# A change to a kernel

A Trainium2 kernel in raw Bass. Each change is traced through the code before it is run; then its result is given, and at the end why.

## The inputs

The reference program's inputs, by name, type and shape:

~~~text
L0_attn_x: float32 [32, 256, 128]
L0_attn_wq: float32 [128, 1024]
L0_attn_wk_down: float32 [128, 64]
L0_attn_wv_down: float32 [128, 64]
L0_attn_wk_up: float32 [32, 128]
L0_attn_wv_up: float32 [32, 128]
L0_attn_wo: float32 [1024, 128]
L0_ffn_switch_w: float32 [128, 8]
L0_ffn_switch_b: float32 [8]
L0_ffn_w1: float32 [8, 128, 512]
L0_ffn_b1: float32 [8, 512]
L0_ffn_w2: float32 [8, 512, 128]
L0_ffn_b2: float32 [8, 128]
L1_attn_w_qkv: float32 [384, 128]
L1_attn_w_out: float32 [128, 128]
L1_attn_b_out: float32 [128]
L1_ffn_w_gate: int32 [384, 128]
L1_ffn_w_up: int32 [384, 128]
L1_ffn_w_down: int32 [128, 384]
L2_attn_ln_gamma: float32 [128]
L2_attn_ln_beta: float32 [128]
L2_attn_W_in: float32 [128, 512]
L2_attn_b_in: float32 [512]
L2_attn_conv_w: float32 [256, 3]
L2_attn_conv_b: float32 [256]
L2_attn_W_delta: float32 [256, 256]
L2_attn_b_delta: float32 [256]
L2_attn_W_out: float32 [256, 128]
L2_attn_b_out: float32 [128]
L2_ffn_W1: float32 [8, 512, 128]
L2_ffn_b1: float32 [8, 512]
L2_ffn_W2: float32 [8, 128, 512]
L2_ffn_b2: float32 [8, 128]
L3_attn_w_in: float32 [256, 128]
L3_attn_b_in: float32 [256]
L3_attn_w_a: float32 [128, 1, 32]
L3_attn_b_a: float32 [128]
L3_attn_w_b: float32 [128, 1, 32]
L3_attn_b_b: float32 [128]
L3_attn_w_out: float32 [128, 256]
L3_attn_b_out: float32 [128]
L3_ffn_wqkv: float32 [2, 128, 1536]
L3_ffn_q_scale: float32 [2, 64]
L3_ffn_k_scale: float32 [2, 64]
L3_ffn_wo: float32 [2, 512, 128]
L3_ffn_ln_g: float32 [2, 128]
L3_ffn_ln_b: float32 [2, 128]
L3_ffn_w1: float32 [2, 128, 682]
L3_ffn_b1: float32 [2, 682]
L3_ffn_w2: float32 [2, 341, 128]
L3_ffn_b2: float32 [2, 128]
~~~

## The kernel

This version passes the check below. Parts that the changes do not touch are left out, as marked.

~~~python
from contextlib import ExitStack
import numpy as np
import concourse.bass as bass
from concourse import mybir
F32 = mybir.dt.float32
I32 = mybir.dt.int32
ALU = mybir.AluOpType
ACT = mybir.ActivationFunctionType
AX = mybir.AxisListType
P = 128
B, T = 32, 256
N = B * T
C = 512
ROUNDS = N // (2 * C)
PAIRS = B // 2
# ... lines 16 to 18 left out
HEADS, N_KV, LAT = 8, 2, 32
# ... lines 20 to 22 left out
TAPS3, DEPTH, DH, WINDOW, HID3 = 32, 2, 64, 64, 341
QKV = 3 * HEADS * DH
BLK = 32
class Step:
    def __init__(self, sem, by):
        self.sem, self.by, self.base, self.per = sem, by, by * PRIME, 0
        self.inc = (sem, by)
    def at(self, i, n=0):
# ... lines 31 to 41 stand in the diff
            STEPS[name].per = 0
STEPS = {}
NUMBER = []
COMPUTE = [
    "mean", "centered", "squared", "variance", "deviation", "logged", "scaled", "normed", "copied",
# ... lines 47 to 53 left out
def cols(i, u, width, parts=2):
    return bass.ds(i * (parts * width) + u * width, width)
def build(nc, a, out):
    ctx = ExitStack()
    with ctx:
        def keep(name, shape, dt=F32):
            return ctx.enter_context(nc.sbuf_tensor(name, shape, dt))
        STEPS.clear()
        NUMBER.clear()
        for n in COMPUTE:
            STEPS[n] = Step(ctx.enter_context(nc.semaphore(n)), 1)
        for n in MOVES:
# ... lines 66 to 72 stand in the diff
            "causal": keep("causal", [P, 2, T]),
            "band": keep("band", [P, 2, T]),
            "eps": keep("eps", [P, 1]),
            "half": keep("minus_half", [P, 16]),
        }
        ps = ctx.enter_context(nc.psum_tensor("banks", [P, 8, C], F32))
# ... lines 79 to 97 left out
def on_chip(nc, mem):
    NUMBER.append(len(NUMBER))
    return lambda name, *shape, dt=F32: mem.enter_context(nc.sbuf_tensor(f"{name}_{NUMBER[-1]}", list(shape), dt))
def bank(ps, n, *shape):
    size = int(np.prod(shape))
    v = ps[:, n, 0:size]
    if len(shape) == 1:
        return v
    names = "abc"[:len(shape)]
    return v.rearrange(f"p ({' '.join(names)}) -> p {' '.join(names)}", **dict(zip(names[1:], shape[1:])))
def start(nc, m, a):
    S = STEPS
    with nc.Block() as block:
        @block.sync
        def _(sp):
            for step in S.values():
                sp.sem_inc(step.sem, step.base)
        @block.gpsimd
# ... lines 116 to 121 stand in the diff
            pool.memset(m["band"][:], 0.0).then_inc(S["g1"].sem, 1)
            pool.wait_ge(S["g1"].sem, PRIME + 2)
            pool.affine_select(out=m["ident"][:], in_=m["ident"][:], compare_op=ALU.not_equal, fill=1.0,
                               base=0, pattern=[[-1, P]], channel_multiplier=1)
            for qb in range(2):
                pool.affine_select(out=m["causal"][:, qb, :], in_=m["causal"][:, qb, :], compare_op=ALU.is_ge,
                                   fill=NEG, base=qb * P, pattern=[[-1, T]], channel_multiplier=1)
                last = pool.affine_select(out=m["band"][:, qb, :], in_=m["band"][:, qb, :], compare_op=ALU.is_ge,
                                          fill=NEG, base=qb * P, pattern=[[-1, T]], channel_multiplier=1)
            last.then_inc(S["g1"].sem, 1)
# ... lines 132 to 137 left out
def load(nc, pairs):
    S = STEPS
    with nc.Block() as block:
        @block.sync
        def _(sp):
            for dst, src in pairs:
                sp.dma_start(dst, src).then_inc(S["loaded"].sem, 16)
            sp.wait_ge(S["loaded"].sem, S["loaded"].base + 16 * len(pairs))
# ... lines 146 to 149 left out
    S = STEPS
# ... lines 151 to 153 left out
        with Stage(R, silu=2, weighed=2, added=2), nc.Block() as block:
# ... lines 155 to 159 left out
                        act.wait_ge(S["first"].sem, PRIME)
# ... lines 161 to 171 left out
                        sp.wait_ge(S["first"].sem, PRIME)
# ... lines 173 to 175 left out
    S = STEPS
# ... lines 177 to 181 left out
def layer_norm(nc, ps, m, src, dst, affine=None, shifted=False):
    S, W = STEPS, 4
    R = N // (W * C)
    with ExitStack() as mem:
        buf = on_chip(nc, mem)
        xc, sq, sd = buf("ln_xc", P, W, C), buf("ln_sq", P, W, C), buf("ln_sd", P, W, C)
# ... lines 188 to 195 left out
        with Stage(R, mean=W, centered=W, squared=W, variance=W, logged=W, deviation=W, scaled=W, normed=W,
# ... lines 197 to 200 left out
                    pool.memset(hs[:], 0.0).then_inc(S["first"].sem, 1)
                    pool.wait_ge(S["first"].sem, S["first"].base + 1)
# ... lines 203 to 220 left out
            def _(act):
                act.preload_act_table_set("natural_log_exp_and_others")
                with act.Fori(0, R) as i:
                    for u in range(W):
                        act.wait_ge(*S["centered"].at(i, u))
                        act.wait_ge(*S["variance"].at(i, u - W))
                        act.activation(sq[:, u], xc[:, u], ACT.Square).then_inc(*S["squared"].inc)
                    for u in range(W):
# ... lines 229 to 233 left out
                        act.activation(sd[:, u], sd[:, u], ACT.Exp, scale=-0.5).then_inc(*S["deviation"].inc)
            @block.vector
            def _(dve):
                with dve.Fori(0, R) as i:
                    for u in range(W):
                        dve.wait_ge(*S["mean"].at(i, u))
                        dve.wait_ge(*S["normed"].at(i, u - W))
                        if shifted:
                            dve.wait_ge(*S["copied"].at(i, u))
                        dve.tensor_tensor(xc[:, u], source(i, u), ps[:, u, :], ALU.subtract)\
                            .then_inc(*S["centered"].inc)
                    for u in range(W):
                        dve.wait_ge(*S["deviation"].at(i, u))
                        if affine:
                            dve.tensor_tensor(xc[:, u], xc[:, u], sd[:, u], ALU.mult).then_inc(*S["scaled"].inc)
                            dve.wait_ge(*S["scaled"].at(i, u))
                            dve.tensor_scalar(dst[:, cols(i, u, C, W)], xc[:, u], gb[:, 0:1], gb[:, 1:2], ALU.mult,
                                              ALU.add).then_inc(*S["normed"].inc)
                        else:
                            dve.tensor_tensor(dst[:, cols(i, u, C, W)], xc[:, u], sd[:, u], ALU.mult)\
                                .then_inc(*S["normed"].inc)
        skip(affine is None, R, "scaled", W)
        skip(not shifted, R, "copied", W)
        if shifted:
            S["first"].base += 1
# ... lines 259 to 278 stand in the diff
        self.ps, self.m, self.mask, self.scale, self.dv, self.k_tile, self.v_at = ps, m, mask, scale, dv, k_tile, v_at
# ... lines 280 to 289 stand in the diff
        self.o = buf("attended_tok", P, 2, HEADS * dv)
    def pe_step(self, pe, i, t, ready):
        S, ps = STEPS, self.ps
        if t < 16:
            u, qb, par, pp = UNITS[t]
            rows, nk = slice(64 * par, 64 * par + 64), P * (qb + 1)
            if t % 8 == 0:
                for what in ready(i, u):
                    pe.wait_ge(*what)
            pe.wait_ge(*S["masked"].at(i, t - 2))
            for a, tile, head in heads_of(pp, par):
# ... lines 301 to 307 stand in the diff
            pe.wait_ge(*S["turned_sb"].at(i, n - 2))
# ... lines 309 to 317 stand in the diff
            if n % 4 == 0:
                pe.wait_ge(*S["attended"].at(i, n // 4 - 2))
            for a, tile, head in heads_of(pp, par):
                at = self.v_at(head)
                for kb in range(qb + 1):
                    mm = pe.matmul(ps[:, 4 + qb, head * self.dv:(head + 1) * self.dv],
                                   self.pt[:, n % 2, (2 * a + kb) * P:(2 * a + kb + 1) * P],
                                   self.v[:, u, kb, at:at + self.dv], start=(kb == 0), stop=(kb == qb))
            mm.then_inc(*S["mixed"].inc)
    def act_step(self, act, i, t):
        S, ps = STEPS, self.ps
        if t < 16:
# ... lines 330 to 344 stand in the diff
            act.wait_ge(*S["mixed"].at(i, n - 2))
            nk = P * (qb + 1)
            act.activation(self.pt[:, n % 2].rearrange("p (a k) -> p a k", a=2)[:, :, 0:nk],
# ... lines 348 to 354 stand in the diff
            dve.reciprocal(self.rs[:, u, qb], self.sums[:, u, qb]).then_inc(*S["rowsum"].inc)
            dve.wait_ge(*S["rowsum"].at(i, n // 4))
            dve.wait_ge(*S["projected"].at(*self.o_read(i, n // 4)))
            dve.tensor_tensor(self.o[:, qb].rearrange("p (h d) -> p h d", h=HEADS),
# ... lines 359 to 375 stand in the diff
    with ExitStack() as mem:
        buf = on_chip(nc, mem)
        wqt, wkut, wvut, wo = buf("wqt", P, HEADS, P), buf("wkut", P, LAT), buf("wvut", P, LAT), buf("wo0", P, HEADS, P)
        wkd, wvd = buf("wkd", P, N_KV * LAT), buf("wvd", P, N_KV * LAT)
        wq, wk, wv = buf("wq_lat", P, HEADS, 64), buf("wk_lat", P, N_KV, 2, 64), buf("wo_lat", P, 2, P)
        xf, ot = buf("xf", P, 2, T), buf("ot", P, 2, 2, T)
        core = Core(nc, ps, m, mem, m["causal"], float(P) ** -0.5, LAT, lambda tile: tile // 2,
# ... lines 383 to 386 left out
        with Stage(1, prep=1, prep_sb=2), nc.Block() as block:
# ... lines 388 to 396 left out
            def _(dve):
                dve.memset(wq[:], 0.0)
                dve.memset(wk[:], 0.0).then_inc(*S["prep_sb"].inc)
                dve.wait_ge(*S["prep_sb"].at(0, 0))
                dve.wait_ge(*S["prep"].at(0, 0))
                dve.tensor_copy(wq[:, :, 0:LAT], bank(ps, 0, HEADS, LAT))
                dve.tensor_copy(wv[:], bank(ps, 1, 2, P))
# ... lines 404 to 451 stand in the diff
                last = dve.tensor_copy(core.kt[:, u].rearrange("p a t -> p (a t)"), src)
            elif k == 3:
                last = dve.tensor_copy(core.v[:, u].rearrange("p a t -> p (a t)"), src[:, 0:P])
            elif k == 4:
                last = dve.tensor_copy(ot[:, u].rearrange("p a t -> p (a t)"), src)
# ... lines 457 to 499 stand in the diff
    with ExitStack() as mem:
        buf = on_chip(nc, mem)
        w1, w2 = buf("w1e", P, EXPERTS, FF0), buf("w2e", P, EXPERTS, FT, P)
        b1, b2 = buf("b1e", P, EXPERTS, FT), buf("b2e", EXPERTS, P)
# ... lines 504 to 507 left out
        xf, lg, ex, r1 = buf("xf", P, 2, C), buf("lg", P, 2, 4, 8), buf("ex", P, 2, 4, 8), buf("r1", P, 2, 4, 4)
# ... lines 509 to 515 left out
        with Stage(R, copied=2, projected=2, prep=2, prep_sb=2, v1=2, v2=2, v3=2, v4=2, v5=2, v6=2, v7=2, v8=2,
# ... lines 517 to 519 left out
            def _(pool):
                pool.iota(rank_i[:], pattern=[[-1, EXPERTS]], base=EXPERTS, channel_multiplier=0)
                pool.memset(pick[:], 0.0).then_inc(S["g5"].sem, 1)
                pool.wait_ge(S["g5"].sem, S["g5"].base + 1)
# ... lines 524 to 526 left out
                with pool.Fori(0, R) as i:
                    for u in range(2):
                        pool.wait_ge(*S["m3"].at(i, HID * (u + 1) - 1 - 2 * HID))
                        pool.wait_ge(S["first"].sem, PRIME)
                        pool.tensor_copy(xf[:, u], m["xn"][:, cols(i, u, C)]).then_inc(*S["copied"].inc)
            @block.tensor
            def _(pe):
                pe.wait_ge(S["g5"].sem, S["g5"].base + 2)
# ... lines 535 to 635 left out
    S = STEPS
    with ExitStack() as mem:
        buf = on_chip(nc, mem)
        wq, wout, bout, blocks = buf("wqkv1", P, 3 * P), buf("wout1", P, P), buf("bout1", P, 1), buf("blocks", P, P)
        xf, ks, kx, kp = buf("xf", P, 2, T), buf("k_min", P, 2, 2, P), buf("k_exp", P, 2, 2, P), buf("k_phi", P, 2, 2, P)
        va = buf("v_one", P, 2, 2, P + 1)
        qs, qx, qp = buf("q_min", P, 2, T), buf("q_exp", P, 2, T), buf("q_phi", P, 2, T)
        kv, kd = buf("kv_heads", P, 2, P), buf("k_heads", P, 2, P)
        z, y = buf("z_inv", P, 2, T), buf("y1", P, 2, T)
        load(nc, [(wq[:], a["L1_attn_w_qkv"]), (wout[:], a["L1_attn_w_out"]), (bout[:], column(a["L1_attn_b_out"]))])
        with Stage(PAIRS, copied=2, projected=2, m1=2, m2=2, m3=2, m4=2, v1=2, v2=2, v3=2, v4=2, v5=2, v6=2, v7=2,
                   v8=2, a1=2, a2=2, a3=2, a4=2), nc.Block() as block:
# ... lines 648 to 663 left out
                        pool.wait_ge(S["first"].sem, PRIME)
                        pool.tensor_copy(xf[:, u], m["xn"][:, cols(i, u, T)]).then_inc(*S["copied"].inc)
# ... lines 666 to 712 left out
                        act.wait_ge(S["first"].sem, PRIME)
# ... lines 714 to 722 left out
                        dve.tensor_scalar(ks[:, u], k_ps, 0.0, None, ALU.min).then_inc(*S["v1"].inc)
# ... lines 724 to 751 left out
def integer_ffn(nc, ps, m, a):
    S, R = STEPS, ROUNDS
    FT = HID1 // P
    with ExitStack() as mem:
        buf = on_chip(nc, mem)
        raw = buf("raw", P, 3, HID1, dt=I32)
# ... lines 758 to 762 left out
        with Stage(R, up=2 * FT, act_a=2 * FT, gated=2 * FT, m1=2 * FT, silu=2, weighed=2, added=2), nc.Block() as block:
# ... lines 764 to 810 left out
    S, R = STEPS, ROUNDS
    IT = INNER // P
    with ExitStack() as mem:
        buf = on_chip(nc, mem)
# ... lines 815 to 932 left out
    S = STEPS
# ... lines 934 to 936 left out
        buf = on_chip(nc, mem)
# ... lines 938 to 941 left out
        with Stage(R, fetched0=4, fetched1=4, m1=2, v1=2, m2=4, silu=4, weighed=4, added=4), nc.Block() as block:
# ... lines 943 to 954 left out
                            sp.wait_ge(S["first"].sem, PRIME)
# ... lines 956 to 990 left out
                        dve.tensor_copy(wc[:, u], ps[:, u, 0:P]).then_inc(*S["v1"].inc)
# ... lines 992 to 998 left out
def conv_mixer(nc, ps, m, a):
    S = STEPS
    SEQS, K = 8, T // BLK
    R = B // SEQS
    SETS, CS = 4, 8
    with ExitStack() as mem:
        buf = on_chip(nc, mem)
# ... lines 1006 to 1022 left out
        W = 3 * BLK
# ... lines 1024 to 1032 left out
        with Stage(R, m1=8, a1=8, v1=8, m2=8, v2=8, a2=4, v3=4, v4=8, m3=4, a3=4), nc.Block() as block:
# ... lines 1034 to 1070 left out
                        act.wait_ge(S["first"].sem, PRIME)
# ... lines 1072 to 1074 left out
            def _(dve):
                with dve.Fori(0, R) as i:
                    for z in range(8):
                        dve.wait_ge(*S["a1"].at(i, z))
                        seqs = zt[:, z % 2, :, z // 2 * 2:z // 2 * 2 + 2, 1:K + 1]
                        dve.transpose(seqs.rearrange("p c b k -> p b k c"),
                                      zb[:, z % 2].rearrange("p (b k t) -> p b k t", b=2, k=K)[:, :, :, ::-1])\
                            .then_inc(*S["v1"].inc)
                    for g in range(SETS):
                        for q in range(2):
# ... lines 1085 to 1087 left out
                            dve.tensor_tensor(cc[:, g % 2, q].rearrange("p (c n) -> p c n", c=CS),
                                              bank(ps, 2 + n % 4, CS, SEQS * K),
                                              bt[:, q, g * CS:(g + 1) * CS].unsqueeze(2)
                                              .to_broadcast([P, CS, SEQS * K]), ALU.add).then_inc(*S["v2"].inc)
                        dve.wait_ge(*S["a2"].at(i, g))
                        for q in range(2):
                            last = dve.tensor_tensor(zt[:, q, g * CS:(g + 1) * CS, :, 1:K + 1],
# ... lines 1095 to 1097 left out
                        last.then_inc(*S["v3"].inc)
# ... lines 1099 to 1105 left out
def local_attention(nc, ps, m, a, layer):
    S = STEPS
    QW = HEADS * DH
    with ExitStack() as mem:
        buf = on_chip(nc, mem)
        wqkv, wo = buf("wqkv3", P, QKV), buf("wo3", P, 4, P)
        rope, tab, qks = buf("rope", P, 2, 4, DH), buf("rope_scaled", P, 2, 4, DH), buf("qk_scale", P, 2, DH)
        hf, qk, sq = buf("hf", P, 2, 1, T), buf("qk_raw", P, 2, 2 * QW), buf("qk_sq", P, 2 * QW)
        st, tw, ot = buf("qk_rot", P, 2, 2 * QW), buf("qk_cross", P, 2, 2 * QW), buf("ot", P, 4, T)
        ss, rn = buf("sumsq", P, 2, 16), buf("rnorm", P, 2, 16)
        core = Core(nc, ps, m, mem, m["band"], 8.0, DH, lambda tile: tile, lambda head: head * DH)
# ... lines 1117 to 1127 stand in the diff
        def freed(i, n):
            x = order[n]
            name, mine = ("freed_act", by_act) if x in by_act else ("freed_dve", by_dve)
            return S[name].at(i, mine.index(x) - (len(mine) if n < 0 else 0))
        core.o_read = lambda i, w: (i, at["ot", w - 2] if w >= 2 else at["ot", w + 2] - len(order))
        def pe_event(pe, i, x):
            kind, r = x
            e = at[x]
            o = ps[:, 6 + e % 2]
# ... lines 1137 to 1148 stand in the diff
            elif kind == "ot":
                pe.wait_ge(*S["attended"].at(i, r))
# ... lines 1151 to 1157 stand in the diff
        def dve_event(dve, i, x):
            kind, r = x
            src = ps[:, 6 + at[x] % 2]
# ... lines 1161 to 1167 stand in the diff
                last = dve.tensor_copy(ot[:, :, r % 2 * P:(r % 2 + 1) * P], bank(ps, 6 + at[x] % 2, 4, P))
            else:
# ... lines 1170 to 1184 stand in the diff
                pool.memset(hf[:], 0.0).then_inc(S["g5"].sem, 1)
                for tb in range(2):
                    for w in range(2):
                        pool.tensor_tensor(tab[:, tb, 2 * w], rope[:, tb, 2 * w], qks[:, w], ALU.mult)
                        last = pool.tensor_tensor(
                            tab[:, tb, 2 * w + 1].rearrange("p (a d) -> p a d", a=2),
                            rope[:, tb, 2 * w + 1].rearrange("p (a d) -> p a d", a=2),
# ... lines 1192 to 1287 stand in the diff
    FT = 3
    with ExitStack() as mem:
        buf = on_chip(nc, mem)
        w1, w2, b1, b2 = buf("w1t", P, 2, FT, P), buf("w2t", P, FT, P), buf("b1t", P, 2, FT), buf("b2t", P, 1)
        gg, hd = buf("gelu_g", P, 2, C), buf("hid3", P, 2, C)
        load(nc, [(w1[:], a["L3_ffn_w1"][layer]), (w2[:], a["L3_ffn_w2"][layer].rearrange("(f p) d -> p f d", p=P)),
                  (b1[:], a["L3_ffn_b1"][layer]), (b2[:], column(a["L3_ffn_b2"][layer]))])
        with Stage(R, up=2 * FT, act_a=2 * FT, gated=2 * FT, m1=2 * FT, added=2), nc.Block() as block:
# ... lines 1296 to 1315 left out
            def _(act):
                with act.Fori(0, R) as i:
                    for h in range(2 * FT):
                        act.wait_ge(*S["up"].at(i, h))
                        act.wait_ge(*S["gated"].at(i, h - 2))
                        act.activation(gg[:, h % 2], ps[:, 2 * (h % 2) + 1, :], ACT.Gelu,
                                       bias=b1[:, 1, h % FT:h % FT + 1]).then_inc(*S["act_a"].inc)
# ... lines 1323 to 1336 left out
    half = np.arange(0, DH, 2, dtype=np.float32)
    t = np.arange(T, dtype=np.float32)
    freqs = t[:, None] * (1.0 / 10000.0 ** (half / DH))[None, :].astype(np.float32)
    base = (half + 0.4 * DH) / (1.4 * DH)
    scale = base[None, :] ** ((t - T // 2) / float(WINDOW // 2))[:, None]
    freqs, scale = np.concatenate([freqs, freqs], -1), np.concatenate([scale, scale], -1)
# ... lines 1343 to 1380 left out
~~~

## The check

Each version is built for the chip and then run in the instruction-level simulator with its race detector on. The run must end, and the outputs must be finite and agree with the reference within bounds. A version can fail by a data race, a semaphore race, a deadlock, NaN or inf, wrong values, a read of memory that it has not written, or a refusal by the build. The simulator fills memory that was never written with NaN and refuses most reads of bytes that still belong to an earlier tile.

## Change 1, to the kernel above

~~~diff
--- before.py
+++ after.py
@@ -31,11 +31,12 @@
         first = self.base + (n + 1) * self.by
         return (self.sem, i * (self.per * self.by) + first)
 class Stage:
-    def __init__(self, rounds, **per):
-        self.rounds, self.per = rounds, per
+    def __init__(self, rounds, early=(), **per):
+        self.rounds, self.early, self.per = rounds, early, per
     def __enter__(self):
         for name, per in self.per.items():
             STEPS[name].per = per
+            STEPS[name].base += (name in self.early) * per * STEPS[name].by
     def __exit__(self, *_):
         for name, per in self.per.items():
             STEPS[name].base += self.rounds * per * STEPS[name].by
@@ -66,7 +67,7 @@
             STEPS[n] = Step(ctx.enter_context(nc.semaphore(n)), 16)
         m = {
             "x": keep("x_res", [P, N]),
-            "xn": keep("xn", [P, N]),
+            "xn": keep("xn", [P, N + T]),
             "s": keep("s_branch", [P, N]),
             "ident": keep("ident", [P, P]),
             "mean": keep("mean_matrix", [P, P]),
@@ -116,6 +117,7 @@
         def _(pool):
             pool.memset(m["ident"][:], 0.0).then_inc(S["g1"].sem, 1)
             pool.memset(m["mean"][:], 1.0 / P)
+            pool.memset(m["xn"][:, N:], 0.0)
             pool.memset(m["eps"][:], EPS)
             pool.memset(m["half"][:], -0.5)
             pool.memset(m["causal"][:], 0.0)
@@ -259,20 +261,35 @@
 def skip(unused, rounds, name, per):
     if unused:
         STEPS[name].base -= rounds * per * STEPS[name].by
-def shift_in(pool, dst, src, i, u, width, free, parts=2):
+def shift_in(pool, dst, src, i, u, width, free, parts=2, first=None):
     S = STEPS
     seqs = width // T
     pool.wait_ge(*free)
     pool.wait_ge(S["first"].sem, PRIME)
     for b in range(seqs):
-        at = i * (parts * width) + u * width + b * T
+        at = (i * (parts * width) + u * width if first is None else first) + b * T
         pool.tensor_copy(dst[0:64, b, :], src[0:64, bass.ds(at, T)])
         last = pool.tensor_copy(dst[64:128, b, 1:T], src[64:128, bass.ds(at, T - 1)])
     last.then_inc(*S["copied"].inc)
 UNITS = [(u, qb, par, pp) for u in range(2) for qb in range(2) for par in range(2) for pp in range(2)]
-TAIL = 6
+TURN, MIX = 2, 3
+STEPS_T = 22
 def heads_of(pp, par):
     return [(a, 2 * pp + a, 2 * (2 * pp + a) + par) for a in range(2)]
+def pass_over(eng, name, n, count):
+    if count:
+        eng.wait_ge(*STEPS[name].at(-1, n - 1))
+        eng.sem_inc(STEPS[name].sem, count)
+def first_ones(eng, name, events, made, make):
+    skipped = 0
+    for n, x in enumerate(events):
+        if made(x):
+            pass_over(eng, name, n - skipped, skipped)
+            skipped = 0
+            make(x)
+        else:
+            skipped += 1
+    pass_over(eng, name, len(events) - skipped, skipped)
 class Core:
     def __init__(self, nc, ps, m, mem, mask, scale, dv, k_tile, v_at):
         buf = on_chip(nc, mem)
@@ -280,10 +297,9 @@
         self.tiles = 4 if dv == DH else 2
         self.qt = buf("qt", P, 2, 4, T)
         self.kt = buf("kt", P, 2, self.tiles, T)
-        self.v = buf("v_tok", P, 2, 2, self.tiles * 2 * DH if dv == DH else N_KV * LAT)
-        self.sm = buf("masked_scores", P, 2, 2, T)
-        self.pr = buf("probs", P, 2, 2, T)
-        self.nm = buf("minus_max", P, 2, 2)
+        self.v = buf("v_tok", P, 2, 2, HEADS * DH if dv == DH else N_KV * LAT)
+        self.pr = buf("probs", P, 4, 2, T)
+        self.nm = buf("minus_max", P, 4, 2)
         self.pt = buf("probs_t", P, 2, C)
         self.sums = buf("row_sums", P, 2, 2, HEADS)
         self.rs = buf("inv_sums", P, 2, 2, HEADS)
@@ -301,7 +317,7 @@
                 mm = pe.matmul(ps[:, t % 2, a * T:a * T + nk], self.qt[rows, u, tile, qb * P:(qb + 1) * P],
                                self.kt[rows, u, self.k_tile(tile), 0:nk], start=True, stop=True)
             mm.then_inc(*S["scores"].inc)
-        n = t - 1
+        n = t - TURN
         if 0 <= n < 16:
             u, qb, par, pp = UNITS[n]
             pe.wait_ge(*S["exps"].at(i, n))
@@ -309,9 +325,9 @@
             for a in range(2):
                 for kb in range(qb + 1):
                     mm = pe.transpose(ps[:, 2 + n % 2, (2 * a + kb) * P:(2 * a + kb + 1) * P],
-                                      self.pr[:, n % 2, a, kb * P:(kb + 1) * P], self.m["ident"][:])
+                                      self.pr[:, n % 4, a, kb * P:(kb + 1) * P], self.m["ident"][:])
             mm.then_inc(*S["turned"].inc)
-        n = t - 2
+        n = t - MIX
         if 0 <= n < 16:
             u, qb, par, pp = UNITS[n]
             pe.wait_ge(*S["turned_sb"].at(i, n))
@@ -330,15 +346,14 @@
             u, qb, par, pp = UNITS[t]
             nk = P * (qb + 1)
             act.wait_ge(*S["rowmax"].at(i, t))
-            act.wait_ge(*S["turned"].at(i, t - 2))
             if t % 4 == 0:
                 act.wait_ge(*S["attended"].at(i, t // 4 - 4))
             for a, tile, head in heads_of(pp, par):
-                last = act.activation(self.pr[:, t % 2, a, 0:nk], self.sm[:, t % 2, a, 0:nk], ACT.Exp,
-                                      bias=self.nm[:, t % 2, a:a + 1],
+                scores = self.pr[:, t % 4, a, 0:nk]
+                last = act.activation(scores, scores, ACT.Exp, bias=self.nm[:, t % 4, a:a + 1],
                                       accum_out=self.sums[:, u, qb, head:head + 1])
             last.then_inc(*S["exps"].inc)
-        n = t - 1
+        n = t - TURN
         if 0 <= n < 16:
             qb = UNITS[n][1]
             act.wait_ge(*S["turned"].at(i, n))
@@ -348,7 +363,18 @@
                            bank(ps, 2 + n % 2, 2, T)[:, :, 0:nk], ACT.Copy).then_inc(*S["turned_sb"].inc)
     def dve_step(self, dve, i, t):
         S, ps = STEPS, self.ps
-        n = t - 3
+        if t < 16:
+            u, qb, par, pp = UNITS[t]
+            nk = P * (qb + 1)
+            dve.wait_ge(*S["scores"].at(i, t))
+            dve.wait_ge(*S["turned"].at(i, t - 4))
+            dve.scalar_tensor_tensor(self.pr[:, t % 4, :, 0:nk], bank(ps, t % 2, 2, T)[:, :, 0:nk], self.scale,
+                                     self.mask[:, qb:qb + 1, 0:nk].to_broadcast([P, 2, nk]), ALU.mult, ALU.add)\
+                .then_inc(*S["masked"].inc)
+            dve.wait_ge(*S["masked"].at(i, t))
+            dve.tensor_reduce(self.nm[:, t % 4, :], self.pr[:, t % 4, :, 0:nk], AX.X, ALU.max, negate=True)\
+                .then_inc(*S["rowmax"].inc)
+        n = t - MIX - 1
         if 0 <= n < 16 and n % 4 == 3:
             u, qb = UNITS[n][0:2]
             dve.wait_ge(*S["mixed"].at(i, n))
@@ -359,17 +385,6 @@
                               bank(ps, 4 + qb, HEADS, self.dv),
                               self.rs[:, u, qb].unsqueeze(2).to_broadcast([P, HEADS, self.dv]), ALU.mult)\
                 .then_inc(*S["attended"].inc)
-        if t < 16:
-            u, qb, par, pp = UNITS[t]
-            nk = P * (qb + 1)
-            dve.wait_ge(*S["scores"].at(i, t))
-            dve.wait_ge(*S["exps"].at(i, t - 2))
-            dve.scalar_tensor_tensor(self.sm[:, t % 2, :, 0:nk], bank(ps, t % 2, 2, T)[:, :, 0:nk], self.scale,
-                                     self.mask[:, qb:qb + 1, 0:nk].to_broadcast([P, 2, nk]), ALU.mult, ALU.add)\
-                .then_inc(*S["masked"].inc)
-            dve.wait_ge(*S["masked"].at(i, t))
-            dve.tensor_reduce(self.nm[:, t % 2, :], self.sm[:, t % 2, :, 0:nk], AX.X, ALU.max, negate=True)\
-                .then_inc(*S["rowmax"].inc)
 CORE = dict(scores=16, masked=16, rowmax=16, exps=16, turned=16, turned_sb=16, mixed=16, rowsum=4, attended=4)
 def latent_attention(nc, ps, m, a):
     S = STEPS
@@ -404,48 +419,57 @@
                 for half in range(2):
                     last = dve.tensor_copy(wk[:, :, half, 0:LAT], wkd[:].rearrange("p (k l) -> p k l", k=N_KV))
                 last.then_inc(*S["prep_sb"].inc)
-        order = [(u, k) for u in range(2) for k in range(4)] + [(u, k) for u in range(2) for k in (4, 5)]
+        when = {t: [] for t in range(STEPS_T)}
+        for k in range(4):
+            when[2 + k].append((1, k))
+            when[10 + k].append((0, k))
+        for u in range(2):
+            when[8 * u + 12].append((u, 4))
+            when[8 * u + 13].append((u, 5))
+        order = [x for t in range(STEPS_T) for x in when[t]]
         at = {x: n for n, x in enumerate(order)}
-        core.o_read = lambda i, w: (i, at[0, 4] if w >= 2 else at[1, 4] - 12)
-        def event(k):
-            return k % 2 + 6
-        def pe_part(pe, i, u, k):
-            e = at[u, k]
+        PER = len(order)
+        core.o_read = lambda i, w: (i, at[0, 4] if w >= 2 else at[1, 4] - PER)
+        early = lambda x: x[0] == 0 and x[1] < 4
+        def pe_part(pe, i, x):
+            u, k = x
+            e = at[x]
+            o = ps[:, 6 + e % 2]
             pe.wait_ge(*S["freed_dve"].at(i, e - 2))
             if k < 2:
                 if k == 0:
-                    pe.wait_ge(*S["copied"].at(i, u))
+                    pe.wait_ge(*S["copied"].at(i, 1 - u))
                 for tile in range(2):
-                    mm = pe.matmul(ps[:, event(e), tile * T:(tile + 1) * T],
+                    mm = pe.matmul(o[:, tile * T:(tile + 1) * T],
                                    wq[:, 2 * (2 * k + tile):2 * (2 * k + tile) + 2].rearrange("p h l -> p (h l)"),
                                    xf[:, u], start=True, stop=True)
             elif k == 2:
                 for kv in range(N_KV):
-                    mm = pe.matmul(ps[:, event(e), kv * T:(kv + 1) * T], wk[:, kv].rearrange("p h l -> p (h l)"),
+                    mm = pe.matmul(o[:, kv * T:(kv + 1) * T], wk[:, kv].rearrange("p h l -> p (h l)"),
                                    xf[:, u], start=True, stop=True)
             elif k == 3:
                 for tb in range(2):
-                    mm = pe.matmul(ps[:, event(e), tb * 64:(tb + 1) * 64], xf[:, u, tb * P:(tb + 1) * P], wvd[:],
+                    mm = pe.matmul(o[:, tb * 64:(tb + 1) * 64], xf[:, u, tb * P:(tb + 1) * P], wvd[:],
                                    start=True, stop=True)
             elif k == 4:
                 pe.wait_ge(*S["attended"].at(i, 2 * u + 1))
                 for c in range(2):
                     for qb in range(2):
-                        mm = pe.transpose(ps[:, event(e), (2 * c + qb) * P:(2 * c + qb + 1) * P],
+                        mm = pe.transpose(o[:, (2 * c + qb) * P:(2 * c + qb + 1) * P],
                                           core.o[:, qb, c * P:(c + 1) * P], m["ident"][:])
             else:
-                pe.wait_ge(*S["freed_dve"].at(i, e - 1))
+                pe.wait_ge(*S["freed_dve"].at(i, at[u, 4]))
                 for c in range(2):
-                    mm = pe.matmul(ps[:, event(e), 0:T], wv[:, c], ot[:, u, c], start=(c == 0), stop=(c == 1))
+                    mm = pe.matmul(o[:, 0:T], wv[:, c], ot[:, u, c], start=(c == 0), stop=(c == 1))
             mm.then_inc(*S["projected"].inc)
-        def dve_part(dve, i, u, k):
-            e = at[u, k]
-            dve.wait_ge(*S["projected"].at(i, e))
+        def dve_part(dve, i, x):
+            u, k = x
+            dve.wait_ge(*S["projected"].at(i, at[x]))
             if k == 0:
-                dve.wait_ge(*S["scores"].at(i, 8 * u - 9))
+                dve.wait_ge(*S["scores"].at(i, -1 if u else 7))
             if k == 3:
-                dve.wait_ge(*S["mixed"].at(i, 8 * u - 9))
-            src = ps[:, event(e)]
+                dve.wait_ge(*S["mixed"].at(i, -1 if u else 7))
+            src = ps[:, 6 + at[x] % 2]
             if k < 2:
                 last = dve.tensor_copy(core.qt[:, u, 2 * k:2 * k + 2].rearrange("p a t -> p (a t)"), src)
             elif k == 2:
@@ -457,43 +481,39 @@
             else:
                 last = dve.tensor_copy(m["s"][:, cols(i, u, T)], src[:, 0:T])
             last.then_inc(*S["freed_dve"].inc)
-        with Stage(PAIRS, copied=2, projected=12, freed_dve=12, **CORE), nc.Block() as block:
+        with Stage(PAIRS, ["copied", "projected", "freed_dve"], copied=2, projected=PER, freed_dve=PER, **CORE), \
+                nc.Block() as block:
             @block.gpsimd
             def _(pool):
+                pass_over(pool, "copied", 0, 1)
+                pool.tensor_copy(xf[:, 0], m["xn"][:, 0:T]).then_inc(*S["copied"].inc)
                 with pool.Fori(0, PAIRS) as i:
-                    for u in range(2):
-                        pool.wait_ge(*S["projected"].at(i, at[u, 3] - 12))
+                    for u in (1, 0):
+                        pool.wait_ge(*S["projected"].at(i, at[u, 3] - PER))
                         pool.wait_ge(S["first"].sem, PRIME)
-                        pool.tensor_copy(xf[:, u], m["xn"][:, cols(i, u, T)]).then_inc(*S["copied"].inc)
+                        at_u = bass.ds(i * (2 * T) + (T if u else 2 * T), T)
+                        pool.tensor_copy(xf[:, u], m["xn"][:, at_u]).then_inc(*S["copied"].inc)
             @block.tensor
             def _(pe):
+                first_ones(pe, "projected", order, early, lambda x: pe_part(pe, -1, x))
                 with pe.Fori(0, PAIRS) as i:
-                    for u in range(2):
-                        for k in range(4):
-                            pe_part(pe, i, u, k)
-                    for t in range(16 + TAIL):
-                        core.pe_step(pe, i, t, lambda i, u: [S["freed_dve"].at(i, at[u, 3])])
-                        if t in (8 + TAIL - 2, 16 + TAIL - 2):
-                            pe_part(pe, i, t // 16, 4)
-                        if t in (8 + TAIL - 1, 16 + TAIL - 1):
-                            pe_part(pe, i, t // 16, 5)
+                    for t in range(STEPS_T):
+                        core.pe_step(pe, i, t, lambda i, u: [S["freed_dve"].at(i, at[u, 3] - (0 if u else PER))])
+                        for x in when[t]:
+                            pe_part(pe, i, x)
             @block.scalar
             def _(act):
                 with act.Fori(0, PAIRS) as i:
-                    for t in range(17):
+                    for t in range(STEPS_T):
                         core.act_step(act, i, t)
             @block.vector
             def _(dve):
+                first_ones(dve, "freed_dve", order, early, lambda x: dve_part(dve, -1, x))
                 with dve.Fori(0, PAIRS) as i:
-                    for u in range(2):
-                        for k in range(4):
-                            dve_part(dve, i, u, k)
-                    for t in range(16 + TAIL):
+                    for t in range(STEPS_T):
                         core.dve_step(dve, i, t)
-                        if t in (8 + TAIL - 2, 16 + TAIL - 2):
-                            dve_part(dve, i, t // 16, 4)
-                        if t in (8 + TAIL - 1, 16 + TAIL - 1):
-                            dve_part(dve, i, t // 16, 5)
+                        for x in when[t]:
+                            dve_part(dve, i, x)
 def experts(nc, ps, m, a):
     S, R = STEPS, ROUNDS
     FT = FF0 // P
@@ -1117,11 +1137,22 @@
         load(nc, [(wqkv[:], a["L3_ffn_wqkv"][layer]), (wo[:], a["L3_ffn_wo"][layer].rearrange("(c p) o -> p c o", p=P)),
                   (rope[:], a["rope"]), (qks[:, 0], a["L3_ffn_q_scale"][layer].partition_broadcast(P)),
                   (qks[:, 1], a["L3_ffn_k_scale"][layer].partition_broadcast(P))])
-        order = []
-        for step in (0, 1, "t0", 2, "t1", 3, "t2", "t3"):
-            order += [(x, step) for x in "qkv"] if isinstance(step, int) else [(x, int(step[1])) for x in ("qt", "kt")]
+        when = {t: [] for t in range(STEPS_T)}
+        for first, r in ((0, 2), (10, 0)):
+            when[first] += [("q", r), ("k", r)]
+            when[first + 1] += [("v", r), ("q", r + 1)]
+            when[first + 2] += [("k", r + 1), ("v", r + 1)]
+            when[first + 5] += [("qt", r), ("kt", r)]
+            when[first + 7] += [("qt", r + 1), ("kt", r + 1)]
+        for w in range(4):
+            when[4 * w + 8].append(("ot", w))
         for u in range(2):
-            order += [("ot", 2 * u), ("ot", 2 * u + 1), ("out", u)]
+            when[8 * u + 13].append(("out", u))
+        pos = {2: 0, 3: 1, 0: 2, 1: 3}
+        NORMS = {first + 2 * (r % 2) + 1: r for first, rr in ((0, 2), (10, 0)) for r in (rr, rr + 1)}
+        ROTATE = {t + 1: r for t, r in NORMS.items()}
+        order = [x for t in range(STEPS_T) for x in when[t]]
+        early = lambda x: x[0] in ("q", "k", "v", "qt", "kt") and x[1] < 2
         at = {x: n for n, x in enumerate(order)}
         by_act = [x for x in order if x[0] in ("q", "k", "v")]
         by_dve = [x for x in order if x not in by_act]
@@ -1137,12 +1168,12 @@
             pe.wait_ge(*freed(i, e - 2))
             if kind in ("q", "k", "v"):
                 if kind == "q" and r % 2 == 0:
-                    pe.wait_ge(*S["copied"].at(i, r // 2))
+                    pe.wait_ge(*S["copied"].at(i, 1 - r // 2))
                 w = "qkv".index(kind) * QW
                 mm = pe.matmul(o, hf[:, r // 2, 0, r % 2 * P:(r % 2 + 1) * P], wqkv[:, w:w + QW], start=True, stop=True)
             elif kind in ("qt", "kt"):
                 if kind == "qt":
-                    pe.wait_ge(*S["unit"].at(i, r))
+                    pe.wait_ge(*S["unit"].at(i, pos[r]))
                 for c in range(4):
                     first = (kind == "kt") * QW + c * P
                     mm = pe.transpose(o[:, c * P:(c + 1) * P], st[:, r % 2, first:first + P], m["ident"][:])
@@ -1151,7 +1182,7 @@
                 for c in range(4):
                     mm = pe.transpose(o[:, c * P:(c + 1) * P], core.o[:, r % 2, c * P:(c + 1) * P], m["ident"][:])
             else:
-                pe.wait_ge(*freed(i, e - 1))
+                pe.wait_ge(*freed(i, at["ot", 2 * r + 1]))
                 for c in range(4):
                     mm = pe.matmul(o[:, 0:T], wo[:, c], ot[:, c], start=(c == 0), stop=(c == 3))
             mm.then_inc(*S["projected"].inc)
@@ -1161,7 +1192,7 @@
             dve.wait_ge(*S["projected"].at(i, at[x]))
             if kind in ("qt", "kt"):
                 if kind == "qt" and r % 2 == 0:
-                    dve.wait_ge(*S["scores"].at(i, 8 * (r // 2) - 9))
+                    dve.wait_ge(*S["scores"].at(i, -1 if r else 7))
                 dst = core.qt if kind == "qt" else core.kt
                 last = dve.tensor_copy(dst[:, r // 2, :, r % 2 * P:(r % 2 + 1) * P], bank(ps, 6 + at[x] % 2, 4, P))
             elif kind == "ot":
@@ -1170,15 +1201,9 @@
                 xn = m["xn"][:, cols(i, r, T)]
                 last = dve.tensor_tensor(xn, xn, src[:, 0:T], ALU.add)
             last.then_inc(*S["freed_dve"].inc)
-        def tails(t):
-            for u in range(2):
-                if t == 8 * u + 8 + TAIL - 3:
-                    yield ("ot", 2 * u)
-                if t == 8 * u + 8 + TAIL - 2:
-                    yield ("ot", 2 * u + 1)
-                if t == 8 * u + 8 + TAIL - 1:
-                    yield ("out", u)
-        with Stage(PAIRS, copied=2, projected=len(order), freed_act=len(by_act), freed_dve=len(by_dve), squared=4,
+        made = ["copied", "projected", "freed_act", "freed_dve", "squared", "sumsq", "rnorm", "v1", "straight",
+                "crossed", "rotated", "unit"]
+        with Stage(PAIRS, made, copied=2, projected=len(order), freed_act=len(by_act), freed_dve=len(by_dve), squared=4,
                    sumsq=4, rnorm=4, v1=4, straight=4, crossed=4, rotated=4, unit=4, **CORE), nc.Block() as block:
             @block.gpsimd
             def _(pool):
@@ -1192,96 +1217,118 @@
                             qks[:, w].rearrange("p (a d) -> p a d", a=2)[:, ::-1], ALU.mult)
                 last.then_inc(S["g5"].sem, 1)
                 pool.wait_ge(S["g5"].sem, S["g5"].base + 2)
+                def shift(i, u, first):
+                    pool.wait_ge(*S["unit"].at(i, 2 * (1 - u) - 1))
+                    shift_in(pool, hf[:, u], m["xn"], i, u, T, S["projected"].at(i, at["v", 2 * u + 1] - len(order)),
+                             first=first)
+                    pool.wait_ge(*S["copied"].at(i, 1 - u))
+                def tile(i, r):
+                    p = pos[r]
+                    pool.wait_ge(*S["freed_act"].at(i, by_act.index(("k", r))))
+                    pool.wait_ge(*S["rotated"].at(i, p - 2))
+                    for w in range(2):
+                        raw = qk[:, r % 2, w * QW:(w + 1) * QW].rearrange("p (h a d) -> p h a d", a=2, d=DH // 2)
+                        last = pool.tensor_tensor(
+                            tw[:, r % 2, w * QW:(w + 1) * QW].rearrange("p (h a d) -> p h a d", a=2, d=DH // 2),
+                            raw[:, :, ::-1, :],
+                            tab[:, r % 2, 2 * w + 1].rearrange("p (a d) -> p a d", a=2).unsqueeze(1)
+                            .to_broadcast([P, HEADS, 2, DH // 2]), ALU.mult)
+                    last.then_inc(*S["crossed"].inc)
+                    pool.wait_ge(*S["v1"].at(i, p))
+                    pool.tensor_tensor(rn[:, r % 2], rn[:, r % 2], m["half"][:], ALU.pow).then_inc(*S["rnorm"].inc)
+                    pool.wait_ge(*S["rnorm"].at(i, p))
+                    pool.wait_ge(*S["rotated"].at(i, p))
+                    heads = st[:, r % 2].rearrange("p (h d) -> p h d", d=DH)
+                    pool.tensor_tensor(heads, heads, rn[:, r % 2].unsqueeze(2).to_broadcast([P, 16, DH]),
+                                       ALU.mult).then_inc(*S["unit"].inc)
+                for name in ("crossed", "rnorm", "unit"):
+                    pass_over(pool, name, 0, 2)
+                pass_over(pool, "copied", 0, 1)
+                shift(-1, 0, 0)
+                tile(-1, 0)
+                tile(-1, 1)
                 with pool.Fori(0, PAIRS) as i:
-                    pool.wait_ge(*S["unit"].at(i, -1))
-                    for u in range(2):
-                        shift_in(pool, hf[:, u], m["xn"], i, u, T, S["projected"].at(i, at["v", 2 * u + 1] - len(order)))
-                    pool.wait_ge(*S["copied"].at(i, 1))
-                    for r in range(4):
-                        pool.wait_ge(*S["freed_act"].at(i, 3 * r + 1))
-                        pool.wait_ge(*S["rotated"].at(i, r - 2))
-                        for w in range(2):
-                            raw = qk[:, r % 2, w * QW:(w + 1) * QW].rearrange("p (h a d) -> p h a d", a=2, d=DH // 2)
-                            last = pool.tensor_tensor(
-                                tw[:, r % 2, w * QW:(w + 1) * QW].rearrange("p (h a d) -> p h a d", a=2, d=DH // 2),
-                                raw[:, :, ::-1, :],
-                                tab[:, r % 2, 2 * w + 1].rearrange("p (a d) -> p a d", a=2).unsqueeze(1)
-                                .to_broadcast([P, HEADS, 2, DH // 2]), ALU.mult)
-                        last.then_inc(*S["crossed"].inc)
-                        pool.wait_ge(*S["v1"].at(i, r))
-                        pool.tensor_tensor(rn[:, r % 2], rn[:, r % 2], m["half"][:], ALU.pow)\
-                            .then_inc(*S["rnorm"].inc)
-                        pool.wait_ge(*S["rnorm"].at(i, r))
-                        pool.wait_ge(*S["rotated"].at(i, r))
-                        heads = st[:, r % 2].rearrange("p (h d) -> p h d", d=DH)
-                        pool.tensor_tensor(heads, heads, rn[:, r % 2].unsqueeze(2).to_broadcast([P, 16, DH]),
-                                           ALU.mult).then_inc(*S["unit"].inc)
+                    shift(i, 1, i * (2 * T) + T)
+                    tile(i, 2)
+                    tile(i, 3)
+                    shift(i, 0, i * (2 * T) + 2 * T)
+                    tile(i, 0)
+                    tile(i, 1)
             @block.tensor
             def _(pe):
+                first_ones(pe, "projected", order, early, lambda x: pe_event(pe, -1, x))
                 with pe.Fori(0, PAIRS) as i:
-                    for x in order[:-6]:
-                        pe_event(pe, i, x)
-                    for t in range(16 + TAIL):
-                        core.pe_step(pe, i, t, lambda i, u: [freed(i, at["kt", 2 * u + 1]),
-                                                             S["freed_act"].at(i, 6 * u + 5)])
-                        for x in tails(t):
+                    for t in range(STEPS_T):
+                        core.pe_step(pe, i, t, lambda i, u: [freed(i, at[x, 2 * u + 1] - (0 if u else len(order)))
+                                                             for x in ("kt", "v")])
+                        for x in when[t]:
                             pe_event(pe, i, x)
+            def act_event(act, i, x):
+                kind, r = x
+                p = pos[r]
+                act.wait_ge(*S["projected"].at(i, at[x]))
+                if kind == "q":
+                    act.wait_ge(*S["straight"].at(i, p - 2))
+                    act.wait_ge(*S["crossed"].at(i, p - 2))
+                    act.wait_ge(*S["squared"].at(i, p - 2))
+                if kind == "v":
+                    act.wait_ge(*S["mixed"].at(i, -1 if r > 1 else 7))
+                    dst = core.v[:, r // 2, r % 2]
+                else:
+                    w = "qk".index(kind)
+                    dst = qk[:, r % 2, w * QW:(w + 1) * QW]
+                act.activation(dst, ps[:, 6 + at[x] % 2], ACT.Copy).then_inc(*S["freed_act"].inc)
+                if kind == "k":
+                    act.wait_ge(*S["sumsq"].at(i, p - 1))
+                    act.wait_ge(*S["freed_act"].at(i, by_act.index(x)))
+                    act.activation(sq[:], qk[:, r % 2], ACT.Square).then_inc(*S["squared"].inc)
             @block.scalar
             def _(act):
+                pass_over(act, "squared", 0, 2)
+                first_ones(act, "freed_act", by_act, early, lambda x: act_event(act, -1, x))
                 with act.Fori(0, PAIRS) as i:
-                    for r in range(4):
-                        act.wait_ge(*S["projected"].at(i, at["q", r]))
-                        act.wait_ge(*S["straight"].at(i, r - 2))
-                        act.wait_ge(*S["crossed"].at(i, r - 2))
-                        act.wait_ge(*S["squared"].at(i, r - 2))
-                        for w in range(2):
-                            act.wait_ge(*S["projected"].at(i, at["qk"[w], r]))
-                            act.activation(qk[:, r % 2, w * QW:(w + 1) * QW], ps[:, 6 + at["qk"[w], r] % 2], ACT.Copy)\
-                                .then_inc(*S["freed_act"].inc)
-                        act.wait_ge(*S["projected"].at(i, at["v", r]))
-                        if r % 2 == 0:
-                            act.wait_ge(*S["mixed"].at(i, 8 * (r // 2) - 9))
-                        act.activation(core.v[:, r // 2, r % 2], ps[:, 6 + at["v", r] % 2], ACT.Copy)\
-                            .then_inc(*S["freed_act"].inc)
-                        act.wait_ge(*S["sumsq"].at(i, r - 1))
-                        act.wait_ge(*S["freed_act"].at(i, 3 * r + 1))
-                        act.activation(sq[:], qk[:, r % 2], ACT.Square).then_inc(*S["squared"].inc)
-                    for t in range(17):
+                    for t in range(STEPS_T):
                         core.act_step(act, i, t)
+                        for x in when[t]:
+                            if x in by_act:
+                                act_event(act, i, x)
             def dve_norms(dve, i, r):
-                dve.wait_ge(*S["squared"].at(i, r))
-                dve.wait_ge(*S["unit"].at(i, r - 2))
+                p = pos[r]
+                dve.wait_ge(*S["squared"].at(i, p))
+                dve.wait_ge(*S["unit"].at(i, p - 2))
                 dve.tensor_reduce(ss[:, r % 2], sq[:].rearrange("p (h d) -> p h d", d=DH), AX.X, ALU.add)\
                     .then_inc(*S["sumsq"].inc)
-                dve.wait_ge(*S["sumsq"].at(i, r))
+                dve.wait_ge(*S["sumsq"].at(i, p))
                 dve.tensor_scalar(rn[:, r % 2], ss[:, r % 2], 1e-24, None, ALU.max).then_inc(*S["v1"].inc)
-                dve.wait_ge(*S["projected"].at(i, at["kt", r - 2] if r >= 2 else at["kt", r + 2] - len(order)))
+                dve.wait_ge(*S["projected"].at(i, at["kt", (r + 2) % 4] - (len(order) if r > 1 else 0)))
                 for w in range(2):
                     last = dve.tensor_tensor(st[:, r % 2, w * QW:(w + 1) * QW].rearrange("p (h d) -> p h d", d=DH),
                                              qk[:, r % 2, w * QW:(w + 1) * QW].rearrange("p (h d) -> p h d", d=DH),
                                              tab[:, r % 2, 2 * w:2 * w + 1].to_broadcast([P, HEADS, DH]), ALU.mult)
                 last.then_inc(*S["straight"].inc)
             def dve_rotate(dve, i, r):
-                dve.wait_ge(*S["straight"].at(i, r))
-                dve.wait_ge(*S["crossed"].at(i, r))
+                dve.wait_ge(*S["straight"].at(i, pos[r]))
+                dve.wait_ge(*S["crossed"].at(i, pos[r]))
                 dve.tensor_tensor(st[:, r % 2], st[:, r % 2], tw[:, r % 2], ALU.add).then_inc(*S["rotated"].inc)
             @block.vector
             def _(dve):
                 dve.wait_ge(S["g5"].sem, S["g5"].base + 2)
+                for name in ("sumsq", "v1", "straight", "rotated"):
+                    pass_over(dve, name, 0, 2)
+                for r in range(2):
+                    dve_norms(dve, -1, r)
+                    dve_rotate(dve, -1, r)
+                first_ones(dve, "freed_dve", by_dve, early, lambda x: dve_event(dve, -1, x))
                 with dve.Fori(0, PAIRS) as i:
-                    for r in range(6):
-                        if r < 4:
-                            dve_norms(dve, i, r)
-                            dve_rotate(dve, i, r)
-                        if r in (1, 2, 3):
-                            dve_event(dve, i, ("qt", r - 1))
-                            dve_event(dve, i, ("kt", r - 1))
-                    for kind in ("qt", "kt"):
-                        dve_event(dve, i, (kind, 3))
-                    for t in range(16 + TAIL):
+                    for t in range(STEPS_T):
                         core.dve_step(dve, i, t)
-                        for x in tails(t):
-                            dve_event(dve, i, x)
+                        if t in NORMS:
+                            dve_norms(dve, i, NORMS[t])
+                        if t in ROTATE:
+                            dve_rotate(dve, i, ROTATE[t])
+                        for x in when[t]:
+                            if x in by_dve:
+                                dve_event(dve, i, x)
         S["g5"].base += 2
 def gelu_ffn(nc, ps, m, a, layer, h_in):
     S, R = STEPS, ROUNDS
~~~

### Trace

1. Hunks, in order.
- `Stage` gains `early`: the base of each named semaphore rises by one round on entry.
- `xn` grows by T columns (1 KiB per partition), and Pool memsets the tail in `start`.
- `shift_in` gains `first`. `TURN`, `MIX`, `STEPS_T`, `pass_over` and `first_ones` are new.
- `Core` drops `sm`. `pr` goes to 4 slots and `nm` to 4 slots.
- `pe_step`, `act_step` and `dve_step` use lags 2, 3 and 4. Banks 0-5 are unchanged.
- Latent attention: a `when` table, banks 6/7 by `at[x] % 2`, early `copied`, `projected`, `freed_dve`, and a prologue with i = -1.
- Local attention: the same scheme with twelve early semaphores, `pos`, `NORMS`, `ROTATE`, and prologues on Pool, PE, ACT and DVE.

2. Semaphore arithmetic. `at(i, n)` is base + (n+1)*by + i*per*by. With an early semaphore, base = old + per*by, so `at(-1, n)` = old + (n+1)*by. The prologue must add exactly `per`, and the loop adds rounds*per, which `__exit__` counts. `first_ones` adds one per made event and `count` per skipped run, giving `len(events)` in all. The balance holds.

3. Space and `xn` tail. `sm` held 2*2*256*4 = 4 KiB, and `pr` grows from 4 to 8 KiB. The core therefore changes by 16 bytes for `nm`. `v_tok` stays at 512 wide for DH (4*2*64 = 8*64). Only 1 KiB is added in `xn`. The last trip i=15 reads columns 8192..8447, which is inside N+T. `pool.memset(m["xn"][:, N:], 0.0)` writes them in an earlier block. Closed.

4. Core slots. Does DVE overwrite `pr[t%4]` too early? `dve.wait_ge(*S["turned"].at(i, t - 4))` waits until the transposes of the last user have read the slot. That also implies the exps that read `nm[t%4]`. Scores in bank t%2 are rewritten after `masked` t-2. The exps run in place after `rowmax` t, and PE reads them after `exps` n. For t=7, `turned` is issued at t=9 and `mixed` at t=10, and DVE attends at t=11. `ot` at t=12 waits for attended index 1. Closed with no cycle.

5. Latent order: (1,0),(1,1),(1,2),(1,3),(0,0),(0,1),(0,2),(0,4),(0,3),(0,5),(1,4),(1,5), so PER=12.
- Prologue on PE: `pass_over` adds 4 to `projected`. (0,0) has e=4 and waits `freed_dve.at(-1, 2)` = old+3.
- Prologue on DVE: its first action is `first_ones(dve, "freed_dve", ...)`, which adds 4 before any wait on new work. PE goes on.
- `copied` is old+1 by `pass_over`, then old+2 by the copy, which meets `at(-1, 1)`.
- (0,2) has e=6 and waits `at(-1, 4)`, the release of (0,0). (0,4) is skipped as event 7 on both sides. (0,3) has e=8 and waits `at(-1, 6)`. The tail of 3 brings both to 12.

Steady state: `qt[:,0]` is rewritten at t=10 after `scores` 7, and `v[:,0]` at t=13 after `mixed` 7. `qt[:,1]` is rewritten at t=2 after `scores` -1. PE at t=8 needs `freed_dve` index 3, made at t=5. Closed.

6. Local order, built from `when`:
- t0: q2, k2 (0,1)
- t1: v2, q3 (2,3)
- t2: k3, v3 (4,5)
- t5: qt2, kt2 (6,7)
- t7: qt3, kt3 (8,9)
- t8: ot0 (10)
- t10: q0, k0 (11,12)
- t11: v0, q1 (13,14)
- t12: k1, v1, ot1 (15,16,17)
- t13: out0 (18)
- t15: qt0, kt0 (19,20)
- t16: ot2 (21)
- t17: qt1, kt1 (22,23)
- t20: ot3 (24)
- t21: out1 (25)

The length is 26. `by_dve` begins qt2, kt2, qt3, kt3, ot0 and has 14 entries. `by_act` begins q2, k2, v2, q3, k3, v3, q0 and has 12.

7. Local prologue on PE. `first_ones` skips events 0..10, and `pass_over(pe, "projected", 0, 11)` brings `projected` to old+11. The first made event is ("q", 0) with e=11. `pe.wait_ge(*freed(i, e - 2))` asks for order[9] = kt3, which is not in `by_act`. The wait is therefore `freed_dve.at(-1, 3)` = old+4. Who adds these four? kt3 is not made in the prologue, so only DVE's skip run can.

8. Local prologue on DVE, in program order: the wait on g5; `pass_over` for sumsq, v1, straight and rotated; then `for r in range(2): dve_norms(dve, -1, r)` with `dve_rotate`; only afterwards `first_ones(dve, "freed_dve", by_dve, ...)`. `freed_dve` stands at old while `dve_norms(-1, 0)` runs. That function opens with `dve.wait_ge(*S["squared"].at(i, p))` with p = pos[0] = 2, so the target is old+3.

9. Who brings `squared` to old+3? ACT's `pass_over(act, "squared", 0, 2)` gives old+2. The third increment is the Square after ("k", 0) in `act_event`. Before it, ACT handles ("q", 0) with `act.wait_ge(*S["projected"].at(i, at[x]))` = `at(-1, 11)` = old+12. Only PE's q0 matmul makes that, and PE stands at the wait of step 7. The cycle is: PE q0 waits `freed_dve` old+4; DVE's skip run stands behind `dve_norms`; `dve_norms` waits `squared` old+3; ACT waits `projected` old+12; PE.

10. Could another increment open it? The freed value is exact by step 2, since latent adds 12 + 16*12 and its base follows. Every other `freed_dve` increment in this stage is later on the same DVE stream. Pool's prologue needs `freed_act` of k0, so it also waits and never touches `freed_dve`. A wait on a queue holds everything behind it in that stream, so DVE cannot reach its `sem_inc`. Nothing opens the cycle.

11. Remaining places. Pool: `unit` is passed over by 2, and `shift(-1,0,0)` waits `unit.at(-1, 1)` = old+2, which is met. `projected.at(-1, 16-26)` lies below old, so it is met at once. `pos` indexes match the order of tiles 2,3,0,1. `st` reuse for r=0 waits kt2 of the same trip, and r=2 waits kt0 of the trip before; both are right. In the steady loop, q0 at t=10 waits kt3, handled by DVE at t=7, so the cycle exists only in the prologue.

12. Weighing. The latent stage holds by step 5, and its riskiest access is the rewrite of `qt[:,0]` at t=10, closed by `scores` 7. The local prologue stops on every schedule, since the cycle is made only of in-order waits. No value or race fault was found ahead of it. The forecast is a hang in the first local attention stage.

Verdict before the run: it deadlocks (chance of passing: 4 in 100).

### Result

The version deadlocked.

~~~text
DeadlockException: Deadlock detected!
simulate(): machine quiescent with 5 timeline(s) still parked — deadlock:
  Core 0: ACT waits for PE, PE waits for DVE, DVE waits for ACT.
  The program has branches, so an instruction said to be still to come may never run.
  Core 0: ACT is stuck at I-6082 (EventSemaphore, just before kernel.py:1280): projected (Sem109) is 327 and must be >= 328. PE I-5594 (Matmult, kernel.py:1173) would add 1, but comes 1 instruction after I-5593, where PE is stuck; 78 more instructions would add to it.
  Core 0: PE is stuck at I-5593 (EventSemaphore, just before kernel.py:1173): freed_dve (Sem111) is 268 and must be >= 272. DVE I-6401 (EventSemaphore, just before kernel.py:1197) would add 7, but comes 14 instructions after I-6379, where DVE is stuck; 41 more instructions would add to it.
  Core 0: DVE is stuck at I-6379 (EventSemaphore, just before kernel.py:1299): squared (Sem102) is 146 and must be >= 147. ACT I-6089 (Activation, kernel.py:1284) would add 1, but comes 5 instructions after I-6082, where ACT is stuck; 20 more instructions would add to it.
  Core 0: SP is stuck at I-6729 (EventSemaphore, just before kernel.py:146): barrier_Pool_Activation_PE_DVE_SP_release (Sem97) is 0 and must be >= 1. PL I-6732 (EventSemaphore) would add 4, but comes 70 instructions after I-5446, where PL is stuck; 11 more instructions would add to it.
  ... the rest is left out
~~~

## Trying a fix

Step 9 found the cycle: `projected` 327/328, `freed_dve` 268/272 and `squared` 146/147 are its three waits. DVE's seven leading passes must precede `dve_norms`. Passing them early leaves ACT's reads of k1 and v1 unordered before qt0 and kt0; PE must wait there.

~~~diff
--- before.py
+++ after.py
@@ -281,7 +281,7 @@
         eng.wait_ge(*STEPS[name].at(-1, n - 1))
         eng.sem_inc(STEPS[name].sem, count)
-def first_ones(eng, name, events, made, make):
+def first_ones(eng, name, events, made, make, done=0):
     skipped = 0
-    for n, x in enumerate(events):
+    for n, x in enumerate(events[done:], done):
         if made(x):
             pass_over(eng, name, n - skipped, skipped)
@@ -1175,4 +1175,5 @@
                 if kind == "qt":
                     pe.wait_ge(*S["unit"].at(i, pos[r]))
+                    pe.wait_ge(*freed(i, at["v", r | 1]))
                 for c in range(4):
                     first = (kind == "kt") * QW + c * P
@@ -1314,4 +1315,6 @@
             def _(dve):
                 dve.wait_ge(S["g5"].sem, S["g5"].base + 2)
+                done = by_dve.index(("qt", 0))
+                pass_over(dve, "freed_dve", 0, done)
                 for name in ("sumsq", "v1", "straight", "rotated"):
                     pass_over(dve, name, 0, 2)
@@ -1319,5 +1322,5 @@
                     dve_norms(dve, -1, r)
                     dve_rotate(dve, -1, r)
-                first_ones(dve, "freed_dve", by_dve, early, lambda x: dve_event(dve, -1, x))
+                first_ones(dve, "freed_dve", by_dve, early, lambda x: dve_event(dve, -1, x), done)
                 with dve.Fori(0, PAIRS) as i:
                     for t in range(STEPS_T):
~~~

PE gets its passes before DVE blocks on `squared`, and `done` keeps the total at 14 and the later indices right. The added `freed_act` wait keeps qt0 and kt0 from overwriting banks 7 and 6 while ACT reads k1 and v1. In the loop, ACT frees those values three steps earlier, so no cycle is expected. The remaining risk is a race that the deadlock hid in the local stage or a later one. Chance of passing: 80 in 100.

The patched version passed the check.

The run confirms that the ring opens and no hidden fault stops the check; the patched version was not run on a chip. The fault is cured. "DVE's seven leading passes must precede `dve_norms`" is too strong: k0 waits for `ot0`, the fifth, so five suffice. k1's read loses its order by the early pass; v1's had none before. PE's wait also binds the loop's `qt` events, and no run tested it alone.

## Why change 1 failed

The deciding rule, from the code and the message, is that an engine's stream stops at an unmet wait, so a credit placed behind that wait cannot help to meet it. Before the change there was no prologue: every event was made inside the loop, in one shared order, and no wait rested on a credit for a skipped event. A chip would hang too: the ring consists only of semaphore waits in program order.

The trace in hindsight. The forecast was right, for the real cause. Steps 7 to 9 decided it and hold: old+4, old+3 and old+12 are the message's 272, 147 and 328. The result bears out step 10 as well: the message names DVE's later instruction as the next to add to `freed_dve`.

Step 11 left one prologue hazard out. ("kt", 0), event 20, waits for event 18, the passed-over ("out", 0), whereas its bank's last real user is ("v", 1), event 16. ACT reads that after the Square for which `dve_norms(dve, -1, 1)` waits, so nothing in the failing version orders the read before the transposes.

("qt", 0) after ("k", 1) differs: there the late credit stood behind that Square, and ACT's copy of k1 comes before it. Moving the credit forward removes that order. The patched version's PE wait for ("v", 1) covers both banks. No run showed the race on ("v", 1), because the deadlock came first; no version that was run has the one on ("k", 1).

To carry over. When a prologue credits skipped events, check for every engine that the credit stands before any wait depending on work that needs it, and that, where a credit meets a wait, that wait or another order still covers the buffer's last real user.
